# A change to a kernel

A Trainium2 kernel in raw Bass. Each change is traced through the code before it is run; then its result is given, and at the end why.

## The inputs

From the reference program:

~~~python
kernel_name = 'mk_perceiver_d2_seqx_r8_4ee57b'
~~~

The reference program's inputs, by name, type and shape:

~~~text
x: float32 [16, 64, 256]
ctx_512: float32 [16, 128, 64]
L0_xattn_Wq: float32 [2048, 256]
L0_xattn_w_kc_q: float32 [16, 128, 192]
L0_xattn_w_kc_kv: float32 [16, 128, 64]
L0_xattn_W_qr: float32 [16, 192, 64]
L0_xattn_W_kr: float32 [16, 64, 64]
L0_xattn_Wo: float32 [256, 2048]
L0_attn_c_attn_w: float32 [256, 768]
L0_attn_c_attn_b: float32 [768]
L0_attn_c_proj_w: float32 [256, 256]
L0_attn_c_proj_b: float32 [256]
L0_attn_cam_gate: float32 [128]
L0_attn_cam_w0: float32 [1]
L0_attn_cam_w1: float32 [1]
L0_ffn_w_gate: float32 [1024, 256]
L0_ffn_w_up: float32 [1024, 256]
L0_ffn_w_down: float32 [256, 1024]
L0_ffn_ln_weight: float32 [1024]
L1_xattn_Wq: float32 [2048, 256]
L1_xattn_w_kc_q: float32 [16, 128, 192]
L1_xattn_w_kc_kv: float32 [16, 128, 64]
L1_xattn_W_qr: float32 [16, 192, 64]
L1_xattn_W_kr: float32 [16, 64, 64]
L1_xattn_Wo: float32 [256, 2048]
L1_attn_W_Q: float32 [16, 256, 128]
L1_attn_b_Q: float32 [16, 128]
L1_attn_W_K: float32 [16, 256, 128]
L1_attn_b_K: float32 [16, 128]
L1_attn_W_V: float32 [16, 256, 128]
L1_attn_b_V: float32 [16, 128]
L1_attn_W_O: float32 [16, 128, 256]
L1_attn_b_O: float32 [256]
L1_ffn_w_gating: float32 [2, 256, 1024]
L1_ffn_w_linear: float32 [1024, 256]
~~~

## The kernel

This version passes the check below. Parts that the changes do not touch are left out, as marked.

~~~python
from contextlib import ExitStack
import numpy as np
import concourse.bass as bass
from concourse import mybir
ALU = mybir.AluOpType
ACT = mybir.ActivationFunctionType
AX = mybir.AxisListType
F32 = mybir.dt.float32
F16 = mybir.dt.float16
BF16 = mybir.dt.bfloat16
F8 = mybir.dt.float8e4
P = 128
B, S, D = 16, 64, 256
L, DC, DCQ, R, K = 128, 64, 192, 64, 128
H = 16
PAIRS = H // 2
TILES = B * S // P
CC = D // P
TH = TILES // 2
BH = B // 2
FFN = 1024
LN_EPS = 1e-5
# ... lines 23 to 31 left out
def wait(eng, sem, value):
    if isinstance(value, int) and value <= 0:
        return
    eng.wait_ge(sem, value)
def accumulate(nc, out, factors):
    last = len(factors) - 1
    for n, (lhs, rhs) in enumerate(factors):
        mm = nc.tensor.matmul(out, lhs, rhs, start=(n == 0), stop=(n == last))
    return mm
def split_factors(hi, lo, other_hi, other_lo):
    return [(hi, other_hi), (hi, other_lo), (lo, other_hi)]
def normalise_steps(nc, g, tag, banks=None, store=None, groups=((0, TH), (TH, TILES)), sem=None):
    m = g.m
    sem = sem or g.sem
# ... lines 46 to 51 stand in the diff
    def statistics(dve, q):
        group = range(*groups[q])
        dve.drain()
        for t in group:
            nc.vector.bn_stats(m.all_stats[:, t, :], m.x[:, t, :])
        dve.drain()
# ... lines 58 to 63 stand in the diff
    def rstd(pool, q):
        pool.wait_ge(moments_done, q + 1)
        rows = slice(*groups[q])
        nc.gpsimd.tensor_tensor(out=m.all_rstd[:, rows], in0=m.all_var[:, rows],
                                in1=m.minus_half[:].broadcast_to([P, rows.stop - rows.start]),
                                op=ALU.pow).then_inc(rstd_done, 1)
    def scale(dve, q):
        dve.wait_ge(rstd_done, q + 1)
        for t in range(*groups[q]):
            nc.vector.tensor_scalar(m.all_xn[:, t, :], m.x[:, t, :], m.all_moments[:, t, 0:1],
                                    m.all_rstd[:, t:t + 1], ALU.subtract, ALU.mult).then_inc(normed, 1)
    def transpose(pe, k):
        pe.wait_ge(normed, 2 * k + 2)
        wait(pe, hi_done if store else lo_done, k - 1)
        for j in range(2):
            for c in range(CC):
                mm = nc.tensor.transpose(turn[k][:, c, j, :], m.all_xn[:, 2 * k + j, c * P:(c + 1) * P],
                                         m.ident[:])
        mm.then_inc(turned, 1)
    def high(act, k):
        act.wait_ge(turned, k + 1)
        if store:
            store(turn[k], k).then_inc(hi_done, 1)
        else:
            nc.scalar.activation(m.xt_hi[:, :, 2 * k:2 * k + 2, :], turn[k], ACT.Copy).then_inc(hi_done, 1)
    def low(dve, k):
        dve.wait_ge(hi_done, k + 1)
        nc.vector.tensor_tensor(m.xt_lo[:, :, 2 * k:2 * k + 2, :], turn[k],
                                m.xt_hi[:, :, 2 * k:2 * k + 2, :], ALU.subtract).then_inc(lo_done, 1)
    def gpsimd(pool):
        for q in range(len(groups)):
            rstd(pool, q)
    def vector(dve):
        statistics(dve, 0)
        statistics(dve, 1)
        scale(dve, 0)
        scale(dve, 1)
        if not store:
            lows(dve)
    def lows(dve):
        for k in range(TWOS):
            low(dve, k)
    def tensor(pe):
        for k in range(TWOS):
            transpose(pe, k)
    def scalar(act):
        for k in range(TWOS):
# ... lines 111 to 116 stand in the diff
    return ln
def rotate_keys_steps(nc, g, own):
    m, a = g.m, g.a
    kv = own.enter_context(nc.sbuf_tensor("kv", [P, B, DC], F32))
    crossed = own.enter_context(nc.sbuf_tensor("kv_crossed", [P, B, DC], F32))
# ... lines 122 to 127 left out
    def gpsimd(pool):
        hd = DC // 2
        cos = m.kcos[:].unsqueeze(1).broadcast_to([P, B, DC])
        sin = m.ksin[:].unsqueeze(1).broadcast_to([P, B, DC])
# ... lines 132 to 137 left out
        nc.gpsimd.tensor_tensor(out=m.kv2[:, :, 0, :], in0=m.kv2[:, :, 0, :], in1=crossed[:],
                                op=ALU.add).then_inc(rotated, 1)
        pool.wait_ge(rotated, 4)
        nc.gpsimd.tensor_scalar(m.kv2[:, :, 1, :], m.kv2[:, :, 0, :], 1.0, None, ALU.mult).then_inc(rotated, 1)
    bank = [g.bank[k][:] for k in (6, 7)]
# ... lines 143 to 167 left out
def latent_query_steps(nc, g, tag, done, first_bank, products=1):
# ... lines 169 to 171 left out
    def high(act, n, u, half):
        act.wait_ge(done, products * (2 * n + half + 1))
        src = g.bank[first_bank + half][:].rearrange("p (b s) -> p b s", b=BH)
        for e in range(2):
            nc.scalar.activation(m.q_stack[0:HD, half * BH:(half + 1) * BH, 2 * n + e, :],
                                 src[e * HD:(e + 1) * HD], ACT.Copy).then_inc(hi_done, 1)
    def low(dve, n, u, half):
        dve.wait_ge(hi_done, 2 * (2 * n + half) + 2)
        src = g.bank[first_bank + half][:].rearrange("p (b s) -> p b s", b=BH)
        for e in range(2):
            at = (slice(half * BH, (half + 1) * BH), 2 * n + e)
            nc.vector.tensor_tensor(m.q_stack[HD:P, at[0], at[1], :], src[e * HD:(e + 1) * HD],
                                    m.q_stack[0:HD, at[0], at[1], :], ALU.subtract).then_inc(lo_done, 1)
    lat = Fields()
    lat.high, lat.low, lat.hi_done, lat.lo_done = high, low, hi_done, lo_done
    return lat
def prepare_attention_weights(nc, g, own):
    m, a = g.m, g.a
    raw = own.enter_context(nc.sbuf_tensor("raw_attn", [P, CC, 3 * D], F32))
# ... lines 191 to 208 left out
    prep = Fields()
    prep.load, prep.split = load, split
# ... lines 211 to 214 left out
def ternary_weight_steps(nc, g, own):
    m = g.m
    size = own.enter_context(nc.sbuf_tensor("ffn_size", [P, 3], F32))
# ... lines 218 to 221 left out
    bank = g.bank[5][:, 0:3]
    def fill_ones(pool):
        nc.gpsimd.memset(ones[:], 1.0).then_inc(filled, 1)
    def size_of(act, k):
        act.wait_ge(g.ffn_loaded, 48)
        nc.scalar.activation(m.ffn_w[k][:].rearrange("p a b -> p (a b)"), m.raw_ffn[:, k, :], ACT.Abs,
                             accum_out=size[:, k:k + 1]).then_inc(sized, 1)
    def sum_rows(pe):
        pe.wait_ge(filled, 1)
        pe.wait_ge(sized, 3)
        nc.tensor.matmul(bank, ones[:], size[:], start=True, stop=True).then_inc(summed, 1)
    def means(dve):
        dve.wait_ge(summed, 1)
        nc.vector.tensor_scalar(m.ffn_mean[:], bank, 1.0 / (FFN * D), QUANT_EPS, ALU.mult, ALU.max).then_inc(meant, 1)
        dve.wait_ge(meant, 1)
        nc.vector.reciprocal(inverse[:], m.ffn_mean[:]).then_inc(inverted, 1)
    def round_weights(pool):
        count = [0]
        def after(ins):
            count[0] += 1
            ins.then_inc(stepped, 1)
            pool.wait_ge(stepped, count[0])
# ... lines 244 to 250 left out
    prep = Fields()
    prep.fill_ones, prep.size_of, prep.sum_rows, prep.means = fill_ones, size_of, sum_rows, means
    prep.round_weights, prep.meant = round_weights, meant
    return prep
def cross_project_plain(nc, g):
    m, a = g.m, g.a
    Q2 = DCQ // 2
    with ExitStack() as own:
        def sb(name, shape, dt):
            return own.enter_context(nc.sbuf_tensor(name, shape, dt))
# ... lines 261 to 280 left out
        prep = prepare_attention_weights(nc, g, own)
        keys = rotate_keys_steps(nc, g, own)
        ln = normalise_steps(nc, g, "ln0")
# ... lines 284 to 315 left out
        def _(pe):
# ... lines 317 to 356 left out
            def step(n, u, i, more):
                v = 1 - u
                if more:
                    multiply_b(n + 1, v)
                project(n, u, 0)
                if isinstance(n, int) and n == 0:
                    for k in (2, 3):
                        ln.transpose(pe, k)
                if more:
                    multiply_m(n + 1, v)
                    multiply_o(n + 1, v)
                if later(n):
                    multiply_a(n + 2, u, i + 2)
                project(n, u, 1)
                if isinstance(n, int) and n in KEY_GROUPS:
                    keys.tensor(pe, KEY_GROUPS[n])
# ... lines 373 to 382 left out
        def _(act):
# ... lines 384 to 398 left out
            def step(n, u, i, more):
                v = 1 - u
                if more:
                    keep_b(n + 1)
                lat.high(act, n, u, 0)
                if isinstance(n, int) and n == 0:
                    for k in (2, 3):
                        ln.high(act, k)
                if more:
                    keep_m(n + 1, v)
                    keep_o(n + 1)
                if later(n):
                    keep_a(n + 2)
                lat.high(act, n, u, 1)
                if isinstance(n, int) and n in KEY_GROUPS:
                    keys.scalar(act, KEY_GROUPS[n])
# ... lines 415 to 423 left out
        def _(dve):
# ... lines 425 to 432 left out
            def step(n, u, i, more):
                lat.low(dve, n, u, 0)
                if isinstance(n, int) and n == 0:
                    for k in (2, 3):
                        ln.low(dve, k)
                if more:
                    keep_m(n + 1, 1 - u)
                    keep_o(n + 1)
                lat.low(dve, n, u, 1)
                if isinstance(n, int) and n in KEY_GROUPS:
                    keys.vector(dve, KEY_GROUPS[n])
# ... lines 444 to 453 left out
def cross_attention(nc, g, tag, weights=None):
    m = g.m
    HP = PAIRS // 2
    with ExitStack() as own:
        def sb(name, shape, dt):
            return own.enter_context(nc.sbuf_tensor(f"{tag}_{name}", shape, dt))
        probs = [sb(f"probs{u}", [P, PAIRS, L], F32) for u in range(2)]
        probs_t = [sb(f"probs_t{u}", [P, PAIRS, P], F32) for u in range(2)]
        keys = [sb(f"keys{u}", [P, DC], F32) for u in range(2)]
        ctx_hi = [sb(f"ctx_hi{v}", [P, PAIRS, 2, S], F16) for v in range(2)]
        ctx_lo = [sb(f"ctx_lo{v}", [P, PAIRS, 2, S], F16) for v in range(2)]
        neg_max = [sb(f"neg_max{u}", [P, PAIRS], F32) for u in range(2)]
        total = [sb(f"total{u}", [P, PAIRS], F32) for u in range(2)]
        inverse = [sb(f"inverse{u}", [P, PAIRS], F32) for u in range(2)]
        scored, maxed, exped = g.sem(f"{tag}_scored"), g.sem(f"{tag}_maxed"), g.sem(f"{tag}_exped")
        inverted, normed = g.sem(f"{tag}_inverted"), g.sem(f"{tag}_normed")
        turned, turn_kept = g.sem(f"{tag}_turned"), g.sem(f"{tag}_turn_kept")
# ... lines 471 to 492 stand in the diff
                for q in range(2):
                    pe.wait_ge(normed, 2 * b + q + 1)
                    wait(pe, turn_kept, 2 * b + q - 1)
                    for n in range(HP):
                        mm = nc.tensor.transpose(turn_bank[q][:, n, :], probs[u][:, q * HP + n, :], m.ident[:])
                    mm.then_inc(turned, 1)
            def score(j, u):
                for q in range(2):
                    wait(pe, exped, 2 * j + q - 3)
                    for n in range(HP):
                        at = 2 * (q * HP + n)
                        lhs = m.q_stack[:, j, at:at + 2, :]
                        mm = accumulate(nc, score_bank[u][q][:, n, :],
                                        [(lhs, m.kvt_hi[:, j, :]), (lhs, m.kvt_lo[:, j, :])])
                    mm.then_inc(scored, 1)
            def mix(b, u):
                pe.wait_ge(turn_kept, 2 * b + 2)
                pe.wait_ge(keys_kept, b + 1)
                wait(pe, mix_kept, b)
                for e in range(2):
# ... lines 513 to 530 stand in the diff
                    if middle:
# ... lines 532 to 571 stand in the diff
                if not head:
                    return
                for u in range(2):
                    j = 2 * i + u
                    wait(pool, mixed, j - 1)
                    nc.gpsimd.tensor_copy(keys[u][:], m.kv2[:, j, 0, :]).then_inc(keys_kept, 1)
                    for q in range(2):
                        at = slice(q * HP, (q + 1) * HP)
                        pool.wait_ge(inverted, 2 * j + q + 1)
                        nc.gpsimd.tensor_tensor(
# ... lines 582 to 591 stand in the diff
                at = slice(q * HP, (q + 1) * HP)
# ... lines 593 to 598 stand in the diff
                    for q in range(2):
                        if middle:
                            at = slice(q * HP, (q + 1) * HP)
# ... lines 602 to 609 stand in the diff
                            dve.wait_ge(scored, 2 * j + q + 1)
# ... lines 611 to 633 stand in the diff
    SCALE = 1.0 / float(np.sqrt(D // H))
    RING = 4
    with ExitStack() as own:
        def sb(name, shape, dt=F32):
            return own.enter_context(nc.sbuf_tensor(f"sa_{name}", shape, dt))
# ... lines 639 to 641 left out
        probs = [sb(f"probs{w}", [P, P]) for w in range(2)]
        probs_t = sb("probs_t", [P, 2, P])
        neg_max = [sb(f"neg_max{w}", [P, 1]) for w in range(2)]
        total = [sb(f"total{w}", [P, 1]) for w in range(2)]
# ... lines 646 to 652 left out
        maxed = [g.sem(f"sa_maxed{w}") for w in range(2)]
        exped = [g.sem(f"sa_exped{w}") for w in range(2)]
        inverted = [g.sem(f"sa_inverted{w}") for w in range(2)]
        normed = [g.sem(f"sa_normed{w}") for w in range(2)]
        turned, turn_kept = g.sem("sa_turned"), g.sem("sa_turn_kept")
        cam_done, cam_tanh, cam_kept = g.sem("sa_cam_done"), g.sem("sa_cam_tanh"), g.sem("sa_cam_kept")
        mixed, mix_kept = g.sem("sa_mixed"), g.sem("sa_mix_kept")
        out_done, added, biased = g.sem("sa_out"), g.sem("sa_added"), g.sem("sa_biased")
        weighed = g.sem("sa_weighed")
        qk_bank = g.bank[0][:].rearrange("p (k n) -> p k n", k=4)
        v_bank, out_bank = g.bank[1][:, 0:D], g.bank[5][:, 0:D]
        score_bank = [g.bank[2][:, w * P:(w + 1) * P] for w in range(2)]
        turn_bank = g.bank[3][:, 0:2 * P].rearrange("p (w n) -> p w n", w=2)
        cam_bank = g.bank[4][:, 0:P]
        mix_bank = g.bank[7][:, 0:D].rearrange("p (c n) -> p c n", c=CC)
        block = own.enter_context(nc.Block())
        STEPS = TILES + 3
        def has(t):
            return 0 <= t < TILES
        STATISTICS, QUANTISED = {6: 0, 7: 1, 8: 2}, {8: 0, 9: 1, 10: 2}
        def turns(i):
# ... lines 674 to 680 stand in the diff
                pool.wait_ge(ln.normed, (q + 1) * TH)
                nc.gpsimd.tensor_tensor(out=m.x[:, rows, :], in0=m.x[:, rows, :],
                                        in1=m.proj_bias[:].unsqueeze(1).broadcast_to([P, TH, D]),
                                        op=ALU.add).then_inc(biased, 1)
            prep.round_weights(pool)
            for k in range(3):
                inputs.rstd(pool, k)
        @block.tensor
        def _(pe):
# ... lines 690 to 707 left out
            def turn(i):
# ... lines 709 to 713 left out
                mm.then_inc(turned, 1)
            def score(i):
                t = i - 2
                wait(pe, maxed[0], min(i, TILES))
                wait(pe, maxed[1], t)
# ... lines 719 to 733 left out
            def mix(t):
                pe.wait_ge(turn_kept, t + 3)
                wait(pe, mix_kept, t)
                for c in range(CC):
                    mm = nc.tensor.matmul(mix_bank[:, c, :], v[t % RING][:, c * P:(c + 1) * P], probs_t[:, 1, :],
                                          start=True, stop=True)
                mm.then_inc(mixed, 1)
            def output(t):
                pe.wait_ge(mix_kept, t + 1)
                if t == 0:
                    pe.wait_ge(prep.meant, 1)
# ... lines 745 to 751 stand in the diff
                if i:
                    turn(i)
                if has(i) or has(i - 2):
                    score(i)
                if has(i + 1):
                    project_qk(i + 1)
                if has(i - 1):
                    context(i - 1)
                if has(i - 3):
# ... lines 761 to 766 stand in the diff
                if has(i - 3):
                    output(i - 3)
        @block.scalar
# ... lines 770 to 775 stand in the diff
                nc.scalar.activation(probs[w][:], masked[w][:], ACT.Exp, bias=neg_max[w][:], scale=-1.0,
                                     accum_out=total[w][:]).then_inc(exped[w], 1)
            def softmax_norm(w, t):
                act.wait_ge(inverted[w], t + 1)
                nc.scalar.activation(probs[w][:], probs[w][:], ACT.Copy, scale=inverse[w][:]).then_inc(normed[w], 1)
            for i in range(STEPS):
                if i:
                    act.wait_ge(turned, i)
# ... lines 784 to 795 left out
                if has(i - 1):
# ... lines 797 to 799 left out
                    nc.scalar.activation(cam[t % 2][:], cam_bank, ACT.Tanh,
                                         scale=m.cam_gate[:]).then_inc(cam_tanh, 1)
                if i == 2:
                    for k in (2, 3):
                        ln.high(act, k)
                if has(i - 3):
                    t = i - 3
                    act.wait_ge(mixed, t + 1)
                    wait(act, out_done, t)
# ... lines 809 to 821 stand in the diff
                wait(dve, exped[w], t)
                nc.vector.tensor_tensor_reduce(
                    out=masked[w][:], in0=score_bank[w], in1=m.mask[:], scale=-SCALE, scalar=BIG,
                    op0=ALU.add, op1=ALU.min, accum_out=neg_max[w][:]).then_inc(maxed[w], 1)
            def invert(w, t):
                dve.wait_ge(exped[w], t + 1)
                wait(dve, normed[w], t)
                nc.vector.reciprocal(inverse[w][:], total[w][:]).then_inc(inverted[w], 1)
            def keep_qk(i):
                dve.wait_ge(qk_done, i + 1)
                wait(dve, scored[1], i - RING + 1)
                nc.vector.tensor_tensor(qk[i % RING][:], qk_bank, m.qk_bias[:].unsqueeze(2).broadcast_to([P, 4, P]),
                                        ALU.add).then_inc(qk_kept, 1)
            def keep_v(i):
# ... lines 836 to 842 stand in the diff
                if has(i):
                    if has(i - 2):
                        dve.wait_ge(scored[1], i - 1)
# ... lines 846 to 853 stand in the diff
                    invert(1, i - 2)
# ... lines 855 to 861 stand in the diff
                    nc.vector.tensor_scalar(cam[t % 2][:], cam[t % 2][:], layer_weight[:], None,
                                            ALU.mult).then_inc(cam_kept, 1)
                if has(i + 1):
                    keep_v(i + 1)
                if i in QUANTISED:
                    dve.wait_ge(prep.meant, 1)
                    inputs.quantise(dve, QUANTISED[i])
                if i == 2:
                    for k in (2, 3):
                        ln.low(dve, k)
                if has(i - 3):
                    t = i - 3
                    dve.wait_ge(out_done, t + 1)
                    dve.wait_ge(biased, 2)
                    nc.vector.tensor_tensor(m.x[:, t, :], m.x[:, t, :], out_bank,
                                            ALU.add).then_inc(added, 1)
                if i in STATISTICS:
                    inputs.statistics(dve, STATISTICS[i])
def ternary_input_steps(nc, g, own):
    m = g.m
    def sb(name, shape, dt=F32):
        return own.enter_context(nc.sbuf_tensor(f"tx_{name}", shape, dt))
# ... lines 884 to 887 left out
    moments_done, rstd_done, ready = g.sem("tx_moments"), g.sem("tx_rstd"), g.sem("tx_ready")
    def statistics(dve, p):
        rows = slice(2 * p, 2 * p + 2)
        dve.drain()
        for t in (2 * p, 2 * p + 1):
            nc.vector.bn_stats(m.all_stats[:, t, :], m.x[:, t, :])
        dve.drain()
        for t in (2 * p, 2 * p + 1):
            nc.vector.bn_aggr(m.all_moments[:, t, :], m.all_stats[:, t, :])
        dve.drain()
        nc.vector.tensor_scalar(m.all_var[:, rows], m.all_moments[:, rows, 1], LN_EPS, None,
                                ALU.add).then_inc(moments_done, 1)
    def rstd(pool, p):
        rows = slice(2 * p, 2 * p + 2)
        pool.wait_ge(moments_done, p + 1)
        nc.gpsimd.tensor_tensor(out=m.all_rstd[:, rows], in0=m.all_var[:, rows],
                                in1=m.minus_half[:].broadcast_to([P, 2]), op=ALU.pow).then_inc(rstd_done, 1)
    def quantise(dve, p):
        rows = slice(2 * p, 2 * p + 2)
# ... lines 907 to 929 left out
    inputs.statistics, inputs.rstd, inputs.quantise, inputs.ready = statistics, rstd, quantise, ready
# ... lines 931 to 936 left out
def first_quad_steps(nc, g):
    m, HALF = g.m, DCQ // 2
    done, high, kept = g.sem("r0_done"), g.sem("r0_high"), g.sem("r0_kept")
# ... lines 940 to 982 left out
def ternary_ffn(nc, g, inputs):
    m = g.m
    FT, FH, PAIRS_X = FFN // P, FFN // 2, TILES // 2
    with ExitStack() as own:
        def sb(name, shape, dt=F32):
            return own.enter_context(nc.sbuf_tensor(f"tf_{name}", shape, dt))
# ... lines 989 to 1005 left out
        down_done, added = g.sem("tf_down"), g.sem("tf_added")
# ... lines 1007 to 1011 left out
        first, ln = first_quad_steps(nc, g), g.ln1
# ... lines 1013 to 1162 left out
            def add(t):
                dve.wait_ge(down_done, t + 1)
                nc.vector.scalar_tensor_tensor(m.x[:, t, :], down_bank[t % 2], down_scale[:, t:t + 1],
                                               m.x[:, t, :], ALU.mult, ALU.add).then_inc(added, 1)
# ... lines 1167 to 1195 left out
def cross_project_rotary(nc, g):
# ... lines 1197 to 1200 left out
    with ExitStack() as own:
# ... lines 1202 to 1210 left out
        turned = [sb(f"turned{r}", [P, 2, TH * P]) for r in range(3)]
# ... lines 1212 to 1226 left out
        ln = g.ln1
# ... lines 1228 to 1367 left out
            def high(unit, side):
                act.wait_ge(folded, NCH * (unit + 1))
                n, half = 2 * (unit // 2) + side, unit % 2
                src = latent_bank[side][:].rearrange("p (b s) -> p b s", b=BH)
                for e in range(2):
                    nc.scalar.activation(m.q_stack[0:HD, half * BH:(half + 1) * BH, 2 * n + e, :],
                                         src[e * HD:(e + 1) * HD], ACT.Copy).then_inc(q_hi, 1)
# ... lines 1375 to 1399 left out
        def _(dve):
            def keep_g(quad, e):
                n = 2 * (quad - 1) + e
                at = slice(e * DCQ, (e + 1) * DCQ)
                for c in range(CC):
# ... lines 1405 to 1407 left out
                    ins = nc.vector.tensor_tensor(lo, g_bank[c], hi, ALU.subtract)
# ... lines 1409 to 1425 left out
            def low(unit, side):
                n, half = 2 * (unit // 2) + side, unit % 2
                dve.wait_ge(q_hi, 2 * (2 * unit + side) + 2)
                src = latent_bank[side][:].rearrange("p (b s) -> p b s", b=BH)
                for e in range(2):
                    at = (slice(half * BH, (half + 1) * BH), 2 * n + e)
                    nc.vector.tensor_tensor(m.q_stack[HD:P, at[0], at[1], :], src[e * HD:(e + 1) * HD],
                                            m.q_stack[0:HD, at[0], at[1], :], ALU.subtract).then_inc(q_lo, 1)
# ... lines 1434 to 1485 left out
def gated_ffn_steps(nc, g, own):
    m, a = g.m, g.a
    FT = FFN // P
    def sb(name, shape, dt=F32):
        return own.enter_context(nc.sbuf_tensor(f"gf_{name}", shape, dt))
# ... lines 1491 to 1502 left out
    down_done, down_kept, added = g.sem("gf_down"), g.sem("gf_down_kept"), g.sem("gf_added")
# ... lines 1504 to 1506 left out
    ln = normalise_steps(nc, g, "gf_ln", banks=(0, 1, 6, 7), store=store_x8)
# ... lines 1508 to 1591 left out
    ffn.ln, ffn.steps, ffn.load, ffn.cast_weight = ln, STEPS, load, cast_weight
    ffn.sync, ffn.tensor, ffn.scalar, ffn.vector = sync, tensor, scalar, vector
    return ffn
def self_attention_rotary(nc, g, ln):
# ... lines 1596 to 1599 left out
    with ExitStack() as own:
        def sb(name, shape, dt=F32):
            return own.enter_context(nc.sbuf_tensor(f"ra_{name}", shape, dt))
        raw, bias, v_bias = m.ra_raw, m.ra_bias, m.ra_v_bias
# ... lines 1604 to 1609 left out
        probs = [sb(f"probs{f}", [P, TH, S]) for f in range(2)]
# ... lines 1611 to 1614 left out
        neg_max = [sb(f"neg_max{f}", [P, TH]) for f in range(2)]
        total = [sb(f"total{f}", [P, TH]) for f in range(2)]
# ... lines 1617 to 1621 left out
        scored, limited, maxed = g.sem("ra_scored"), g.sem("ra_limited"), g.sem("ra_maxed")
        exped = g.sem("ra_exped")
        inverted, normed = g.sem("ra_inverted"), g.sem("ra_normed")
        turned, turn_kept, cleared = g.sem("ra_turned"), g.sem("ra_turn_kept"), g.sem("ra_cleared")
        mixed, z_high, mix_kept = g.sem("ra_mixed"), g.sem("ra_z_high"), g.sem("ra_mix_kept")
        summed, added = g.sem("ra_summed"), g.sem("ra_added")
        qk_bank = [g.bank[0], g.bank[1]]
        v_bank = g.bank[2][:].rearrange("p (t n) -> p t n", t=TH)
        score_bank = g.bank[3][:, 0:TH * S].rearrange("p (t n) -> p t n", t=TH)
        turn_bank = g.bank[4][:, 0:TH * S]
        mix_bank = g.bank[5][:]
        out_bank = [g.bank[k][:].rearrange("p (t n) -> p t n", t=2) for k in (6, 7)]
# ... lines 1634 to 1637 left out
        def unit_loop(eng, step, before_last=lambda: None):
# ... lines 1639 to 1657 left out
        def _(sp):
            def load_bias(n):
# ... lines 1660 to 1662 left out
                sp.dma_start(bias[v][:], a["l1_attn_b"][n % H]).then_inc(bias_loaded[v], 16)
            def load_v_bias(n):
                v = n % 2
                sp.wait_ge(v_bias_loaded[v], 16 * (n // 2))
                sp.wait_ge(mix_kept, n - 1)
                sp.dma_start(v_bias[v][:], a["l1_attn_bv"][n % H]).then_inc(v_bias_loaded[v], 16)
            for n in range(2, UNITS + 5):
# ... lines 1670 to 1676 left out
                    load_v_bias(n - 5)
                if n in FFN_LOADS:
                    ffn.load(sp, FFN_LOADS.index(n))
            ffn.sync(sp)
# ... lines 1681 to 1687 stand in the diff
                                        in1=out_bias[:].unsqueeze(1).broadcast_to([P, TH, D]),
                                        op=ALU.add).then_inc(biased, 1)
            def step(n, f, i, half):
                project, score, mix, out = stages(n)
                e = f % 2
                if project:
                    for k in range(2):
                        pool.wait_ge(crossing, 2 * n + k + 1)
                        nc.gpsimd.tensor_tensor(out=direct[e][k][:], in0=direct[e][k][:],
                                                in1=crossed[k][:], op=ALU.add).then_inc(roped, 1)
                if score:
                    pool.wait_ge(inverted, n)
                    nc.gpsimd.tensor_tensor(out=probs[1 - e][:], in0=probs[1 - e][:],
                                            in1=inverse[1 - e][:].unsqueeze(2).broadcast_to([P, TH, S]),
                                            op=ALU.mult).then_inc(normed, 1)
                if not isinstance(n, int) or n + 2 < UNITS:
                    split_rotary_low(nc, g, pool, n + 2, (f + 2) % 4)
                if isinstance(n, int) and n in (H, UNITS - 4):
                    pool.wait_ge(tables, 64)
                    add_bias(0 if n == H else 1)
                if isinstance(n, int) and n == H + 3:
                    ffn.ln.rstd(pool, 0)
# ... lines 1710 to 1712 left out
        def _(pe):
# ... lines 1714 to 1720 left out
            def output(n, e, half):
                pe.wait_ge(mix_kept, n - 2)
                pe.wait_ge(g.ra_wo_low, 4)
                first, last = (isinstance(n, int) and (n - 3) % H == at for at in (0, H - 1))
                if first:
                    wait(pe, added, 2 * (n // H))
                    pe.wait_ge(ln.ready, ln.ready_count)
                head = (n - 3) % H if isinstance(n, int) else n - 3 - half * H
                for q in range(TP):
                    for k in range(2):
                        hi, lo = (z[1 - e][:, 2 * q + k, :] for z in (z_hi, z_lo))
                        factors = split_factors(hi, lo, wo_hi[:, head, :], wo_lo[:, head, :])
                        for j, (lhs, rhs) in enumerate(factors):
                            mm = nc.tensor.matmul(out_bank[q][:, k, :], lhs, rhs,
                                                  start=(first and k == 0 and j == 0),
                                                  stop=(last and j == len(factors) - 1), skip_group_check=True)
                mm.then_inc(summed, 1)
            def step(n, f, i, half):
# ... lines 1739 to 1802 left out
        def _(act):
            def step(n, f, i, half):
# ... lines 1805 to 1818 left out
                if score:
                    act.wait_ge(maxed, n)
                    wait(act, turned, n - 2)
                    for t in range(TH):
                        ins = nc.scalar.activation(probs[1 - e][:, t, :], masked[1 - e][:, t, :], ACT.Exp,
                                                   bias=neg_max[1 - e][:, t:t + 1], scale=-1.0,
                                                   accum_out=total[1 - e][:, t:t + 1])
# ... lines 1826 to 1850 left out
        def _(dve):
            def rope(n, e, trips, k):
# ... lines 1853 to 1857 left out
                for dst, lo, out_lo, table, rows in (
                        (direct[e][k], 0, 0, cos, P), (crossed[k], HD, 0, sin, HD),
                        (crossed[k], 0, HD, sin, HD)):
                    ins = nc.vector.scalar_tensor_tensor(
                        dst[out_lo:out_lo + rows].rearrange("p t (b s) -> p (t b) s", b=2),
                        src[lo:lo + rows], bias[e][lo:lo + rows, k:k + 1],
                        table[lo:lo + rows].unsqueeze(1).broadcast_to([rows, BH, S]),
                        ALU.add, ALU.mult)
                ins.then_inc(crossing, 1)
            def step(n, f, i, half):
# ... lines 1868 to 1871 left out
                if score:
                    wait(dve, exped, n - 2)
                    dve.wait_ge(tables, 64)
                    dve.wait_ge(scored, n)
                    nc.vector.scalar_tensor_tensor(masked[1 - e][:], score_bank, -SCALE,
                                                   mask[:, 0:S].unsqueeze(1).broadcast_to([P, TH, S]),
                                                   ALU.mult, ALU.add).then_inc(limited, 1)
                    dve.wait_ge(limited, n)
                    nc.vector.tensor_reduce(neg_max[1 - e][:], masked[1 - e][:], AX.X, ALU.min).then_inc(maxed, 1)
# ... lines 1881 to 1887 stand in the diff
                    for q in range(TP):
                        at = slice((n - 3) // H * TH + 2 * q, (n - 3) // H * TH + 2 * q + 2)
                        nc.vector.tensor_tensor(m.x[:, at, :], m.x[:, at, :], out_bank[q],
                                                ALU.add).then_inc(added, 1)
                if isinstance(n, int) and n == H + 3:
                    ffn.ln.statistics(dve, 0)
                if isinstance(n, int) and n == UNITS - 4:
                    ffn.ln.scale(dve, 0)
                if score:
                    dve.wait_ge(exped, n)
                    wait(dve, normed, n - 2)
                    nc.vector.reciprocal(inverse[1 - e][:], total[1 - e][:]).then_inc(inverted, 1)
                if mix:
                    dve.wait_ge(z_high, n - 1)
                    nc.vector.scalar_tensor_tensor(z_lo[e][:].rearrange("p t n -> p (t n)"), mix_bank,
                                                   v_bias[e][:], z_hi[e][:].rearrange("p t n -> p (t n)"),
                                                   ALU.add, ALU.subtract).then_inc(mix_kept, 1)
# ... lines 1905 to 1911 stand in the diff
                ffn.vector(dve, i)
                if i == 1:
                    ffn.ln.statistics(dve, 1)
                if i == 2:
                    ffn.ln.scale(dve, 1)
def build_program(nc, a):
    with ExitStack() as ctx:
        def sb(name, shape, dt=F32):
            return ctx.enter_context(nc.sbuf_tensor(name, shape, dt))
        bank = [ctx.enter_context(nc.psum_tensor(f"bank{k}", [P, 512], F32)) for k in range(8)]
# ... lines 1922 to 1929 left out
        m.all_stats, m.all_moments = sb("all_stats", [P, TILES, 6]), sb("all_moments", [P, TILES, 2])
        m.all_var, m.all_rstd = sb("all_var", [P, TILES]), sb("all_rstd", [P, TILES])
# ... lines 1932 to 1939 left out
        g.m, g.a, g.bank = m, a, bank
        layer_sems = []
        def sem(name):
            layer_sems.append(nc.alloc_semaphore(name=name))
            return layer_sems[-1]
        g.sem = sem
# ... lines 1946 to 1958 left out
        with ExitStack() as layer:
            def lb(name, shape, dt=F32):
                return layer.enter_context(nc.sbuf_tensor(f"l0_{name}", shape, dt))
# ... lines 1962 to 1971 left out
            m.q_stack = layer.enter_context(nc.sbuf_tensor("l0_q_stack", [P, B, H, S], F16))
            m.out_hi = layer.enter_context(nc.sbuf_tensor("l0_out_hi", [P, PAIRS, D], F16))
            m.out_lo = layer.enter_context(nc.sbuf_tensor("l0_out_lo", [P, PAIRS, D], F16))
            cross_project_plain(nc, g)
            weights = ternary_weight_steps(nc, g, layer)
# ... lines 1977 to 1986 left out
        m.ra_bias, m.ra_v_bias = ([sb(f"ra_{n}{v}", [P, w]) for v in range(2)] for n, w in (("bias", 2), ("v_bias", 1)))
# ... lines 1988 to 1990 left out
        with ExitStack() as layer:
            m.q_stack = layer.enter_context(nc.sbuf_tensor("l1_q_stack", [P, B, H, S], F16))
            m.out_hi = layer.enter_context(nc.sbuf_tensor("l1_out_hi", [P, PAIRS, D], F16))
            m.out_lo = layer.enter_context(nc.sbuf_tensor("l1_out_lo", [P, PAIRS, D], F16))
# ... lines 1995 to 2028 left out
def laid_out(inputs):
# ... lines 2030 to 2044 left out
    bias = np.asarray(inputs["L0_attn_c_attn_b"])
# ... lines 2046 to 2086 left out
~~~

## The check

Each version is built for the chip and then run in the instruction-level simulator with its race detector on. The run must end, and the outputs must be finite and agree with the reference within bounds. A version can fail by a data race, a semaphore race, a deadlock, NaN or inf, wrong values, a read of memory that it has not written, or a refusal by the build. The simulator fills memory that was never written with NaN and refuses most reads of bytes that still belong to an earlier tile.

## Change 1, to the kernel above

~~~diff
--- before.py
+++ after.py
@@ -46,6 +46,7 @@
     moments_done, rstd_done = sem(f"{tag}_moments"), sem(f"{tag}_rstd")
     normed, turned = sem(f"{tag}_normed"), sem(f"{tag}_turned")
     hi_done, lo_done = sem(f"{tag}_hi"), sem(f"{tag}_lo")
+    counted, aggregated = sem(f"{tag}_counted"), sem(f"{tag}_aggregated")
     banks = banks or (6, 7, 6, 7)
     turn = [g.bank[k][:].rearrange("p (c j n) -> p c j n", c=CC, j=2) for k in banks]
     TWOS = TILES // 2
@@ -58,6 +59,16 @@
         for t in group:
             nc.vector.bn_aggr(m.all_moments[:, t, :], m.all_stats[:, t, :])
         dve.drain()
+        rows = slice(*groups[q])
+        nc.vector.tensor_scalar(m.all_var[:, rows], m.all_moments[:, rows, 1], LN_EPS, None,
+                                ALU.add).then_inc(moments_done, 1)
+    def count(dve, t):
+        nc.vector.bn_stats(m.all_stats[:, t, :], m.x[:, t, :]).then_inc(counted, 1)
+    def aggregate(dve, t):
+        dve.wait_ge(counted, t + 1)
+        nc.vector.bn_aggr(m.all_moments[:, t, :], m.all_stats[:, t, :]).then_inc(aggregated, 1)
+    def variance(dve, q):
+        dve.wait_ge(aggregated, groups[q][1])
         rows = slice(*groups[q])
         nc.vector.tensor_scalar(m.all_var[:, rows], m.all_moments[:, rows, 1], LN_EPS, None,
                                 ALU.add).then_inc(moments_done, 1)
@@ -111,6 +122,7 @@
             high(act, k)
     ln = Fields()
     ln.statistics, ln.scale, ln.lows = statistics, scale, lows
+    ln.count, ln.aggregate, ln.variance = count, aggregate, variance
     ln.rstd, ln.transpose, ln.high, ln.low = rstd, transpose, high, low
     ln.gpsimd, ln.vector, ln.tensor, ln.scalar = gpsimd, vector, tensor, scalar
     ln.ready, ln.ready_count, ln.normed = hi_done if store else lo_done, TWOS, normed
@@ -471,22 +483,18 @@
         keys_kept = g.sem(f"{tag}_keys")
         mixed, mix_high, mix_kept = g.sem(f"{tag}_mixed"), g.sem(f"{tag}_mix_high"), g.sem(f"{tag}_mix_kept")
         out_done, added = g.sem(f"{tag}_out"), g.sem(f"{tag}_added")
-        ln = normalise_steps(nc, g, f"{tag}_ln")
+        ln = normalise_steps(nc, g, f"{tag}_ln", groups=[(2 * q, 2 * q + 2) for q in range(TILES // 2)])
         score_bank = [[g.bank[k][:].rearrange("p (n l) -> p n l", n=HP) for k in banks]
                       for banks in ((0, 1), (6, 7))]
         turn_bank = [g.bank[k][:].rearrange("p (n l) -> p n l", n=HP) for k in (2, 3)]
-        mix_bank, out_bank = g.bank[4][:], g.bank[5][:, 0:D]
+        mix_bank = g.bank[4][:]
+        out_bank = [g.bank[k][:, 0:D] for k in (5,) * (TILES - 2) + (0, 1)]
         mix_view = mix_bank.rearrange("p (n s) -> p n s", n=PAIRS)
         block = own.enter_context(nc.Block())
-        def tile_loop(eng, step, after=lambda i: None):
-            step(0, 0, True, False, False)
-            step(1, 1, True, True, False)
-            for i in range(2, TILES):
-                step(i, i % 2, True, True, True)
-                after(i)
-            step(TILES, 0, False, True, True)
-            after(TILES)
-            step(TILES + 1, 1, False, False, True)
+        SCALED = (5, 7)
+        def tile_loop(eng, step):
+            for i in range(TILES + 3):
+                step(i, i % 2, i < TILES, 1 <= i <= TILES, 2 <= i <= TILES + 1)
         @block.tensor
         def _(pe):
             def turn(b, u):
@@ -513,18 +521,32 @@
                     mm = nc.tensor.matmul(mix_view[e * DC:(e + 1) * DC], keys[u][:],
                                           probs_t[u][:, :, e * S:(e + 1) * S], start=True, stop=True)
                 mm.then_inc(mixed, 1)
-            def output(t, u, v):
+            def output(t, u):
+                v = t % 2
                 if u == 0:
                     pe.wait_ge(mix_kept, 2 * t + 2)
-                    wait(pe, added, t)
+                    if t < TILES - 2:
+                        wait(pe, added, t)
                 for n in range(u * HP, (u + 1) * HP):
                     hi, lo = (c[v][:, n, :, :].rearrange("p b s -> p (b s)") for c in (ctx_hi, ctx_lo))
                     factors = split_factors(hi, lo, m.out_hi[:, n, :], m.out_lo[:, n, :])
                     for k, (lhs, rhs) in enumerate(factors):
-                        mm = nc.tensor.matmul(out_bank, lhs, rhs, start=(n == 0 and k == 0),
+                        mm = nc.tensor.matmul(out_bank[t], lhs, rhs, start=(n == 0 and k == 0),
                                               stop=(n == PAIRS - 1 and k == len(factors) - 1))
                 if u == 1:
                     mm.then_inc(out_done, 1)
+            def last_output():
+                t = TILES - 1
+                pe.wait_ge(mix_high, B)
+                for n in range(PAIRS):
+                    hi = ctx_hi[t % 2][:, n, :, :].rearrange("p b s -> p (b s)")
+                    nc.tensor.matmul(out_bank[t], hi, m.out_hi[:, n, :], start=(n == 0), stop=False)
+                    nc.tensor.matmul(out_bank[t], hi, m.out_lo[:, n, :], start=False, stop=False)
+                pe.wait_ge(mix_kept, B)
+                for n in range(PAIRS):
+                    lo = ctx_lo[t % 2][:, n, :, :].rearrange("p b s -> p (b s)")
+                    mm = nc.tensor.matmul(out_bank[t], lo, m.out_hi[:, n, :], start=False, stop=(n == PAIRS - 1))
+                mm.then_inc(out_done, 1)
             def step(i, v, head, middle, tail):
                 for u in range(2):
                     j, b = 2 * i + u, 2 * i + u - 2
@@ -532,40 +554,45 @@
                         turn(b, u)
                     if head:
                         score(j, u)
+                    if u and tail and i < TILES + 1:
+                        output(i - 2, 0)
+                    if not u and 3 <= i < TILES + 2:
+                        output(i - 3, 1)
                     if middle:
                         mix(b, u)
-                    if tail:
-                        output(i - 2, u, v)
-            def after(i):
-                if i == TILES:
-                    for k in range(2):
-                        ln.transpose(pe, k)
-            tile_loop(pe, step, after)
+                    if middle and not head:
+                        pe.wait_ge(exped, 2 * B - 1 + u)
+                        ln.transpose(pe, u)
+                    if u and i == TILES + 1:
+                        last_output()
+            tile_loop(pe, step)
         @block.scalar
         def _(act):
+            def exponentials(j, u, q):
+                act.wait_ge(maxed, 2 * j + q + 1)
+                wait(act, turned, 2 * j + q - 3)
+                for n in range(q * HP, (q + 1) * HP):
+                    e = nc.scalar.activation(probs[u][:, n, :], score_bank[u][q][:, n - q * HP, :],
+                                             ACT.Exp, bias=neg_max[u][:, n:n + 1],
+                                             accum_out=total[u][:, n:n + 1])
+                e.then_inc(exped, 1)
             def step(i, v, head, middle, tail):
                 for u in range(2):
                     j, b = 2 * i + u, 2 * i + u - 2
+                    if head:
+                        exponentials(j, u, 0)
                     if middle:
                         act.wait_ge(mixed, b + 1)
                         wait(act, out_done, i - 2)
                         nc.scalar.activation(ctx_hi[1 - v][:, :, u, :], mix_view, ACT.Copy).then_inc(mix_high, 1)
                     if head:
-                        for q in range(2):
-                            act.wait_ge(maxed, 2 * j + q + 1)
-                            wait(act, turned, 2 * j + q - 3)
-                            for n in range(q * HP, (q + 1) * HP):
-                                e = nc.scalar.activation(probs[u][:, n, :], score_bank[u][q][:, n - q * HP, :],
-                                                         ACT.Exp, bias=neg_max[u][:, n:n + 1],
-                                                         accum_out=total[u][:, n:n + 1])
-                            e.then_inc(exped, 1)
-            def after(i):
-                if weights and 3 <= i < 6:
-                    weights.size_of(act, i - 3)
-                if i == TILES:
-                    for k in range(2):
-                        ln.high(act, k)
-            tile_loop(act, step, after)
+                        exponentials(j, u, 1)
+                    if middle and not head:
+                        ln.high(act, u)
+            tile_loop(act, step)
+            if weights:
+                for k in range(2):
+                    weights.size_of(act, k)
         @block.gpsimd
         def _(pool):
             def step(i, v, head, middle, tail):
@@ -582,10 +609,12 @@
                             out=probs[u][:, at, :], in0=probs[u][:, at, :],
                             in1=inverse[u][:, at].unsqueeze(2).broadcast_to([P, HP, L]),
                             op=ALU.mult).then_inc(normed, 1)
+                    if u == 0 and i in SCALED:
+                        ln.rstd(pool, SCALED.index(i))
             if weights:
                 weights.fill_ones(pool)
             tile_loop(pool, step)
-            ln.rstd(pool, 0)
+            ln.rstd(pool, 2)
         @block.vector
         def _(dve):
             def invert(j, u, q):
@@ -593,6 +622,10 @@
                 dve.wait_ge(exped, 2 * j + q + 1)
                 wait(dve, normed, 2 * j + q - 3)
                 nc.vector.reciprocal(inverse[u][:, at], total[u][:, at]).then_inc(inverted, 1)
+            def keep_low(b, w, u):
+                dve.wait_ge(mix_high, b + 1)
+                nc.vector.tensor_tensor(ctx_lo[w][:, :, u, :], mix_view, ctx_hi[w][:, :, u, :],
+                                        ALU.subtract).then_inc(mix_kept, 1)
             def step(i, v, head, middle, tail):
                 for u in range(2):
                     j, b = 2 * i + u, 2 * i + u - 2
@@ -602,8 +635,14 @@
                             dve.wait_ge(turned, 2 * b + q + 1)
                             wait(dve, mixed, b - 1)
                             nc.vector.tensor_copy(probs_t[u][:, at, :], turn_bank[q]).then_inc(turn_kept, 1)
+                        if i == TILES and u == 0 and q == 1:
+                            keep_low(b - 1, 1 - v, 1 - u)
                         if (head, middle)[u == 0]:
                             invert(j - 1, 1 - u, q)
+                        if q == 0 and (tail, middle)[u] and not (i == TILES and u == 0):
+                            if i == TILES + 1:
+                                ln.low(dve, 0)
+                            keep_low(b - 1, (v, 1 - v)[u], 1 - u)
                     if head:
                         for q in range(2):
                             at = slice(q * HP, (q + 1) * HP)
@@ -611,23 +650,29 @@
                             wait(dve, exped, 2 * j + q - 3)
                             nc.vector.tensor_reduce(neg_max[u][:, at], score_bank[u][q], AX.X, ALU.max,
                                                     negate=True).then_inc(maxed, 1)
-                    if middle:
-                        dve.wait_ge(mix_high, b + 1)
-                        nc.vector.tensor_tensor(ctx_lo[1 - v][:, :, u, :], mix_view, ctx_hi[1 - v][:, :, u, :],
-                                                ALU.subtract).then_inc(mix_kept, 1)
-                    if tail and u == 1:
-                        t = i - 2
-                        dve.wait_ge(out_done, t + 1)
-                        nc.vector.tensor_tensor(m.x[:, t, :], m.x[:, t, :], out_bank,
-                                                ALU.add).then_inc(added, 1)
-            def after(i):
-                if i == TILES - 1:
-                    ln.statistics(dve, 0)
-                elif i == TILES:
-                    ln.scale(dve, 0)
-                    for k in range(2):
-                        ln.low(dve, k)
-            tile_loop(dve, step, after)
+                    if i == TILES + 1 and u == 0:
+                        ln.low(dve, 1)
+                    if i >= 3 and u == 0:
+                        add(i - 3)
+                    norm(i, u)
+            def add(t):
+                dve.wait_ge(out_done, t + 1)
+                nc.vector.tensor_tensor(m.x[:, t, :], m.x[:, t, :], out_bank[t], ALU.add).then_inc(added, 1)
+            def norm(i, u):
+                if u == 1 and 3 <= i < TILES + 2:
+                    dve.wait_ge(added, i - 2)
+                    ln.count(dve, i - 3)
+                    if i == TILES + 1:
+                        ln.scale(dve, 2)
+                if u == 0 and 4 <= i < TILES + 3:
+                    ln.aggregate(dve, i - 4)
+                    if i in SCALED:
+                        ln.variance(dve, SCALED.index(i))
+                    if i == TILES + 1:
+                        ln.variance(dve, 2)
+                    if i - 1 in SCALED:
+                        ln.scale(dve, SCALED.index(i - 1))
+            tile_loop(dve, step)
     return ln
 def self_attention_cam(nc, g, ln, inputs, prep):
     m = g.m
@@ -674,7 +719,7 @@
             return slice(0 if has(i - 1) else 1, 2 if has(i - 3) else 1)
         @block.gpsimd
         def _(pool):
-            ln.rstd(pool, 1)
+            ln.rstd(pool, 3)
             pool.wait_ge(g.l0_loaded, 16 * L0_LOADS)
             for q in range(2):
                 rows = slice(q * TH, (q + 1) * TH)
@@ -745,7 +790,6 @@
                 wait(pe, added, t)
                 accumulate(nc, out_bank, [(ctx_t[:, c, :], m.attn_proj[:, c, :])
                                           for c in range(CC)]).then_inc(out_done, 1)
-            prep.sum_rows(pe)
             project_qk(0)
             project_v(0)
             for i in range(STEPS):
@@ -761,6 +805,8 @@
                     mix(i - 3)
                 if has(i + 1):
                     project_v(i + 1)
+                if i == 0:
+                    prep.sum_rows(pe)
                 if i == 2:
                     for k in (2, 3):
                         ln.transpose(pe, k)
@@ -770,6 +816,7 @@
         def _(act):
             act.wait_ge(weighed, 1)
             nc.scalar.activation(sig[:], layer_weight[:], ACT.Exp, scale=-1.0).then_inc(weighed, 1)
+            prep.size_of(act, 2)
             def softmax_exp(w, t, i):
                 act.wait_ge(maxed[w], t + 1)
                 wait(act, turned, i)
@@ -809,13 +856,16 @@
                     nc.scalar.activation(ctx_t[:], mix_bank, ACT.Copy).then_inc(mix_kept, 1)
         @block.vector
         def _(dve):
+            ln.count(dve, TILES - 1)
             dve.wait_ge(g.l0_loaded, 16 * L0_LOADS)
             nc.vector.scalar_tensor_tensor(layer_weight[:], m.cam_w1[:], 0.5, m.cam_w0[:],
                                            ALU.mult, ALU.add).then_inc(weighed, 1)
+            ln.aggregate(dve, TILES - 1)
             dve.wait_ge(weighed, 2)
             nc.vector.tensor_scalar(sig[:], sig[:], 1.0, None, ALU.add).then_inc(weighed, 1)
             dve.wait_ge(weighed, 3)
             nc.vector.reciprocal(layer_weight[:], sig[:]).then_inc(weighed, 1)
+            ln.variance(dve, 3)
             dve.wait_ge(weighed, 4)
             def softmax_max(w, t):
                 dve.wait_ge(scored[w], t + 1)
@@ -836,7 +886,6 @@
                 dve.wait_ge(v_done, i + 1)
                 wait(dve, mixed, i - RING + 1)
                 nc.vector.tensor_tensor(v[i % RING][:], v_bank, m.v_bias[:], ALU.add).then_inc(v_kept, 1)
-            prep.means(dve)
             keep_qk(0)
             keep_v(0)
             for i in range(STEPS):
@@ -846,8 +895,8 @@
                     softmax_max(0, i)
                 if has(i - 2):
                     softmax_max(1, i - 2)
-                if i == 0:
-                    ln.statistics(dve, 1)
+                if i == 1:
+                    prep.means(dve)
                 if has(i):
                     invert(0, i)
                 if has(i - 2):
@@ -855,7 +904,7 @@
                 if has(i + 1):
                     keep_qk(i + 1)
                 if i == 1:
-                    ln.scale(dve, 1)
+                    ln.scale(dve, 3)
                 if has(i - 1):
                     t = i - 1
                     dve.wait_ge(cam_tanh, t + 1)
@@ -1681,7 +1730,7 @@
         @block.gpsimd
         def _(pool):
             nc.gpsimd.memset(probs_t[:], 0.0).then_inc(cleared, 1)
-            ln.rstd(pool, 1)
+            ln.rstd(pool, 3)
             def add_bias(half):
                 rows = slice(half * TH, (half + 1) * TH)
                 nc.gpsimd.tensor_tensor(out=m.x[:, rows, :], in0=m.x[:, rows, :],
@@ -1881,7 +1930,7 @@
                 if project:
                     rope(n, e, 2 * i + f // 2 + 1, 1)
                 if isinstance(n, int) and n == 0:
-                    ln.scale(dve, 1)
+                    ln.scale(dve, 3)
                 if isinstance(n, int) and n >= 3 and (n - 3) % H == H - 1:
                     dve.wait_ge(biased, (n - 3) // H + 1)
                     dve.wait_ge(summed, n - 2)
@@ -1905,7 +1954,9 @@
                 if isinstance(n, int) and n == 1:
                     for k in (2, 3):
                         ln.low(dve, k)
-            ln.statistics(dve, 1)
+            ln.count(dve, TILES - 1)
+            ln.aggregate(dve, TILES - 1)
+            ln.variance(dve, 3)
             dve.wait_ge(tables, 64)
             unit_loop(dve, step, lambda: ffn.vector(dve, 0))
             for i in range(1, ffn.steps):
~~~

### Trace

1. Hunks in order.
- `normalise_steps`: new semaphores `counted`, `aggregated`; new `count`, `aggregate`, `variance`; they are exported.
- `cross_attention` set-up: four groups of two tiles; `out_bank` becomes a list, bank 5 for t=0..5, bank 0 for t=6, bank 1 for t=7; one loop i=0..10 with v=i%2.
- PE: `output` split over two steps, `last_output` for t=7, transposes 0 and 1 at i=8.
- ACT: exponentials of q=0 go before the `ctx_hi` copy; `size_of` for k=0,1 at the end.
- GpSimd: `rstd` 0 and 1 at i=5 and 7, `rstd(2)` after the loop.
- DVE: `keep_low`, `add` and `norm` are moved and delayed.
- `self_attention_cam`: `rstd(3)`, `count`/`aggregate`/`variance` of the last group, `scale(3)`; `size_of(2)`, `sum_rows` and `means` moved.
- `self_attention_rotary`: `rstd(3)`, `scale(3)`, the last group's statistics.

2. Statistics. `count(t)` runs at i=t+3, u=1, after `dve.wait_ge(added, i - 2)`, that is t+1. `aggregate(t)` runs at i=t+4 and waits counted t+1. Variance 0 at i=5 needs aggregated 2, and `aggregate(1)` has just been issued. Variance 1 at i=7 needs 4, from `aggregate(3)`. Variance 2 at i=9 needs 6, from `aggregate(5)`. At i=10 `aggregate(6)` runs; tile 7 is counted in the next function, then `variance(3)` needs 8. Every count is met by earlier DVE instructions, and the DVE-to-DVE reads have semaphores.

3. Does the rstd order match? `rstd(q)` waits moments_done q+1, in order 0, 1, 2, 3. GpSimd steps 5 and 7 have head true, so the early return is not taken. `scale` 0, 1 and 2 come at i=6, 8 and 9, after their rstd could run. `transpose(1)` needs normed 4, from `scale(1)` at DVE i=8, u=0. That sits behind `add(5)`, which waits out_done 6, produced by PE `output(5,1)` at i=8, u=0, earlier in PE's queue. No cycle here.

4. PSUM reuse. `output(6,0)` at i=8, u=1 starts in bank 0 without an `added` wait. The last scores there are j=14, q=0. PE has just issued `turn(15)`, which waits normed 31, hence inverted, hence exped 31, past exped 29. Bank 1 for t=7 is later still. `ln.transpose(pe, 0)` writes bank 6 after `pe.wait_ge(exped, 31)`, the end of j=15, q=0; `transpose(1)` waits 32 for bank 7. The banks are released by those waits.

5. Can the mix chain stall? `mix(b)` waits mix_kept b, so `keep_low(b-1)` must not lie behind `mix(b)` on DVE. At step (i,u) it stands after the q=0 copy, waiting only mix_high b, from the previous ACT step. PE's two turns of b wait turn_kept 2b-1 and 2b, and the second is given by the q=0 copy, before `keep_low`. At i=9, u=0, `low(0)` waits hi_done 1, from ACT i=8, u=0, which depends on `transpose(0)` after `mix(14)`. Then `keep_low(15)` lets `last_output` finish. No deadlock appears.

6. Which `ctx` buffer belongs to which tile? ACT writes `ctx_hi[1 - v][:, :, u, :]` for b=2i+u-2, tile i-1, so the index is (i-1)%2. PE reads with `v = t % 2`. Trial of `keep_low(b - 1, (v, 1 - v)[u], 1 - u)`:
- i=2, u=0: b-1=1, tile 0, index v=0. Correct.
- i=2, u=1: b-1=2, tile 1, index 1-v=1. Correct.
- i=5, u=0: b-1=7, tile 3, index v=1. Correct.
- i=9, u=0: b-1=15, tile 7, index v=1. Correct.

7. The exception is i=8, u=0, replaced by `keep_low(b - 1, 1 - v, 1 - u)` at q=1. Here v=0, b=14, b-1=13, slot 1. Batch 13 belongs to tile 6: ACT wrote it at i=7, v=1, into `ctx_hi[0][:, :, 1, :]`. The call passes w=1-v=1. So it computes `mix_view` of batch 13 minus `ctx_hi[1]` slot 1, batch 11's high part, and writes `ctx_lo[1][:, :, 1, :]`. The u=0 index used everywhere else is v, which is 0 here.

8. Who still reads `ctx_lo[1]` then? Tile 5 has index 1. `output(5, 0)` is at i=7, u=1, and `output(5, 1)` at i=8, u=0, reading pairs 4 to 7 of `ctx_lo[1][:, n, :, :]`, both slots. On PE that is after `turn(14)` and before `mix(14)`.
The DVE write follows waits turned 29 and 30, mixed at 13 (`wait(dve, mixed, b - 1)`) and mix_high 14. Turned 30 is incremented by the last transpose of `turn(14)`, issued before `output(5,1)`. Mixed 13 is older. Mix_high 14 comes from ACT i=7, u=1, which waited out_done 5, covering only tile 4. DVE's first wait on out_done 6 is `add(5)`, after the write.

9. Is the opposite order forced? `output(5,1)` has u=1, so it waits on nothing, and no earlier instruction of the PE queue waits for mix_kept 14. That first happens at `mix(14)`, after it. So the write by DVE and the read by PE of `ctx_lo[1]` slot 1 have no order either way. The Trainium skill's overview says engines are independent and only semaphores order them. This is a write-after-read race.

10. The value effects come as well. `ctx_lo[0]` slot 1 is never refreshed for batch 13, so tile 6 uses batch 9's residual, a small error since it is only the fp16 residue. Tile 5 may read a large wrong low part, the difference of two batches' mixes, if the DVE lands first. `ctx_lo[1]` slot 1 is rewritten by `keep_low(15)`, so tile 7 recovers. Nothing becomes NaN: all these buffers were written earlier.

11. Remaining places. `add(t)` reads `out_bank[t]` after out_done t+1, and bank 5 is restarted only after `added` t. `sum_rows` writes bank 5 at i=0, `means` reads it at i=1, and PE's first `output` there is at i=3 and for t=0 waits meant 1. `sized` reaches 3 through `size_of(act, 2)` in the next block. `ln.rstd(3)` and `scale(3)` pair with `variance(3)`, and `scale(3)` stands before `ln.low(2)`. Operands are SBUF for GpSimd, and DVE takes one PSUM input each time. These close.

12. Weighing: every wait can be met, so the run reaches i=8, and there the wrong buffer index makes an unordered DVE write against the PE read in `output(5, 1)`. With the race detector on, that is met before any comparison of values. Wrong values are the second candidate, should the detector stay silent. The forecast is a data race on `ctx_lo[1]`.

Verdict before the run: it fails with a data race (chance of passing: 4 in 100).

### Result

The version failed with a data race.

~~~text
RaceCondition: Single-core race (core 0)
WRITE(c0_ctx_lo1) without proper synchronization with prior op READ(c0_ctx_lo1) which is PE instruction #779, but this WRITE is only synchronized with PE instructions through #776.
Prior Instruction I-1470 :  PE Matmult out=[dt.float32@bank5_set:[[512, 128], [1, 256]]] in=[dt.float16@l0_out_hi_set+1024:[[2048, 128], [1, 256]], dt.float16@c0_ctx_lo1_set+512:[[1024, 128], [1, 128]]] start_tensor_calc=False stop_tensor_calc=False tile_size=(128, 128) tile_position=(0, 0) 
Current Instruction I-2241 : DVE TensorTensor wait:S[c0_mix_high]>=14 out=[dt.float16@c0_ctx_lo1_set+64:[[1024, 128], [128, 8], [1, 64]]] in=[dt.float32@bank4_set:[[512, 128], [1, 512]], dt.float16@c0_ctx_hi1_set+64:[[1024, 128], [128, 8], [1, 64]]] op=AluOpType.subtract  update:S[c0_mix_kept]++1
~~~

## Trying a fix

Step 7 found it: at `i == TILES`, `u == 0`, `keep_low(b - 1, 1 - v, 1 - u)` selects `c0_ctx_lo1`. The DVE write I-2241, waiting mix_high 14, is ordered only through PE #776, short of reader #779, I-1470. Batch 13 needs index `v`.

~~~diff
--- before.py
+++ after.py
@@ -637,5 +637,5 @@
                             nc.vector.tensor_copy(probs_t[u][:, at, :], turn_bank[q]).then_inc(turn_kept, 1)
                         if i == TILES and u == 0 and q == 1:
-                            keep_low(b - 1, 1 - v, 1 - u)
+                            keep_low(b - 1, v, 1 - u)
                         if (head, middle)[u == 0]:
                             invert(j - 1, 1 - u, q)
~~~

Batch 13 now goes to `ctx_lo[0]`, last read for tile 4. Its wait on mix_high 14 follows ACT's wait on out_done 5, which covers those reads. The later calls for batches 14 and 15 follow out_done 6 before writing `ctx_lo[1]`. No semaphore count or space changes. The remaining risk is a second fault in the moved statistics or later blocks, hidden until now; recounting their waits shows none. Chance of passing: 90 in 100.

The patched version passed the check.

The run confirms that one index closes the reported race and that the detector and value bounds accept the rest of the change; it proves no other hunk alone, and the patched version was not run on a chip. The patch cures the fault: the write now goes to the buffer of its own tile. It adds no wait and gives up no part of the change. The printed code shows no second call to mend. The printed waits alone do not order the count of tile 7 or the reuse of banks 0 and 1.

## Why change 1 failed

The deciding rule comes from the code: a tile's halves live at index t % 2, and a write into `ctx_lo` must follow the outputs of the tile two before. ACT's `wait(act, out_done, i - 2)` gives that only for the tile's own index.

Before the change, the subtraction stood in its batch's own step with `1 - v`, so the index and that wait agreed.

A chip could meet this race: the overview page of the Trainium skill says that engines run in parallel and synchronise only through semaphores.

The trace in hindsight. The forecast was right, by the right cause: steps 7 to 9 decided it.

Step 5 is false in "the second is given by the q=0 copy": `wait(pe, turn_kept, 2 * b + q - 1)` asks 2b at q=1, which the q=1 copy of batch b-1 supplies. The finding of no deadlock survives, since `keep_low(b - 1)` needs nothing that comes after `mix(b)` on PE.

Step 2 is too broad in "the DVE-to-DVE reads have semaphores" for tile 7: `ln.count(dve, TILES - 1)` reads what `add(7)` wrote, while the last printed wait on `added` before it, at i=9, asks only 7. That order does not come from a printed wait.

Step 11 leaves out banks 0 and 1, which `add(6)` and `add(7)` read and the next function writes again. The pass of the patched version shows that the check met no other fault in the rest of the change. Step 10's stale residue for tile 6 is the same wrong index, and the patched version does not have it.

To carry over. When a call is moved across loop steps, evaluate its double-buffer index in each branch, a special-case one included, and compare it with the index that the buffer's writer and reader use for the same tile.
